# A change to a kernel

A Trainium2 kernel in raw Bass. Each change is traced through the code before it is run; then its result is given, and at the end why.

## The inputs

From the reference program:

~~~python
kernel_name = 'mk_flamingo_gated_d1_seqx_r8_1b50e6'
~~~

The reference program's inputs, by name, type and shape:

~~~text
x: float32 [32, 64, 256]
ctx_2048: float32 [32, 64, 256]
mask_BxSx4224_bf0: bool [32, 64, 528]
g_xattn: float32 [1]
g_ffn: float32 [1]
L0_xattn_wq: float32 [256, 256]
L0_xattn_wk: float32 [256, 256]
L0_xattn_wv: float32 [256, 256]
L0_xattn_wo: float32 [256, 256]
L0_ffn_gate_w: float32 [8, 256]
L0_ffn_expert_fc1: float32 [8, 176, 256]
L0_ffn_expert_fc2: float32 [8, 176, 256]
L0_ffn_expert_proj: float32 [8, 256, 176]
L0_ffn_shared_fc1: float32 [704, 256]
L0_ffn_shared_fc2: float32 [704, 256]
L0_ffn_shared_proj: float32 [256, 704]
L0_ffn_shared_gate_w: float32 [1, 256]
~~~

## The kernel

This version passes the check below. Parts that the changes do not touch are left out, as marked.

~~~python
from contextlib import ExitStack
import concourse.bass as bass
from concourse import mybir
P = 128
N_TOK, D = 2048, 256
KD = D // P
SEQ = 64
CH = 512
N_CH = N_TOK // CH
TPC = CH // P
N_T = N_TOK // P
N_E, TOP = 8, 2
# ... lines 13 to 36 left out
SW_HEAD = SW_W - SW_TAIL
SW_PIECE = SW_HEAD // (N_CH - 1)
# ... lines 39 to 78 left out
def build(nc, x, ctx_t, wa, sw, ew, rw, gates, consts, rconsts, out):
    with ExitStack() as stack:
# ... lines 81 to 127 left out
        KEEP = WK[:, 3704:3704 + N_E * (TPC + 1)]
# ... lines 129 to 143 left out
        st1 = sb("ln1_stats", [P, TPC, 6], F32)
# ... lines 145 to 165 left out
        B = [stack.enter_context(nc.psum_tensor(f"bank{i}", [P, 512], F32)) for i in range(8)]
# ... lines 167 to 185 left out
        a_xt, a_ct, a_qk, a_v, a_exp, a_pt, a_x2t, a_lg = map(
            sem, ("a_xt", "a_ct", "a_qk", "a_v", "a_exp", "a_pt", "a_x2t", "a_lg"))
        v_st1, v_mv1, v_xn, v_xt, v_qk, v_v, v_mx, v_pt = map(
            sem, ("v_st1", "v_mv1", "v_xn", "v_xt", "v_qk", "v_v", "v_mx", "v_pt"))
        v_rd, v_x2, v_st2, v_mv2, v_x2t, v_lg = map(
            sem, ("v_rd", "v_x2", "v_st2", "v_mv2", "v_x2t", "v_lg"))
        g_var1, g_rs1, g_var2, g_rs2, g_ct = map(sem, ("g_var1", "g_rs1", "g_var2", "g_rs2", "g_ct"))
        v_keep, a_xn, a_xn2, g_pw1, g_pw2 = map(sem, ("v_keep", "a_xn", "a_xn2", "g_pow1", "g_pow2"))
        v_r, v_sh, a_r, a_gs, v_oh, p_r, v_pos, v_eid = map(
            sem, ("v_route", "v_shift", "a_route", "a_gate", "v_onehot", "p_route", "v_pos", "v_eid"))
# ... lines 196 to 202 left out
        LAST = N_CH - 1
        LAST_FIRST = (LAST,) + tuple(range(LAST))
        E_STEPS = SLOT_TILES + 2
        def e_steps(step):
            for s in range(E_STEPS):
                step(s, s % 4, s // 4)
        def live(s, back):
            return 0 <= s - back < SLOT_TILES
        def rows_bank(t):
            return B[2 + t] if t < 2 else B[t % 2]
        def first_bank(c, p):
            return B[6 + p] if c == 1 else B[p]
        def pair(s, j):
            return 2 * ((j + (s < PRE)) % 2)
        def at_least(eng, semaphore, n):
            if n > 0:
                eng.wait_ge(semaphore, n)
        @block.sync
        def _(sp):
            def load_x(c):
                sp.dma_start(XNR[:, c * TPC:(c + 1) * TPC, :], x[c]).then_inc(d_x[c], 16)
            def load_sw(n):
                sp.dma_start(STF, sw[:, n * SW_PIECE:(n + 1) * SW_PIECE]).then_inc(d_sw, 16)
            def load_ctx(c):
                sp.wait_ge(a_ct, c)
                sp.wait_ge(g_ct, c)
                sp.dma_start(CR, ctx_t[c]).then_inc(d_ct, 16)
            for p in range(2):
                sp.dma_start(XNR[:, 2 * p:2 * p + 2, :], x[0][:, 2 * p:2 * p + 2, :]).then_inc((d_x[0], d_x0)[p], 16)
            for i in range(3):
# ... lines 233 to 240 stand in the diff
            sp.wait_ge(wa_hi, 4)
            sp.wait_ge(wa_lo, 4)
            load_sw(0)
            for c in range(N_CH):
                if c == 1:
                    sp.wait_ge(zeroed, 1)
                    sp.dma_start(xs_d[VOID:VOID + P, :], PADROW[:]).then_inc(d_zero, 16)
                    for j in range(TPC):
                        sp.dma_start(y2_t[0, LAST][:, j, :], PADROW[:, 0:D]).then_inc(d_zero, 16)
                if c + 2 < N_CH:
                    if c > 0:
                        load_x(c + 2)
                    load_ctx(c + 2)
                if c < LAST:
                    sp.wait_ge(sw_hi, c + 1)
                    sp.wait_ge(sw_lo, c + 1)
                    if c + 1 < LAST:
                        load_sw(c + 1)
                    else:
                        for i in range(2):
                            sp.dma_start(ST[:, i, :], sw[:, SW_HEAD + i * 1024:SW_HEAD + (i + 1) * 1024]).then_inc(d_sw, 16)
                if c == LAST:
                    sp.wait_ge(v_x2, 4 * c + 2)
                    sp.dma_start(y2_t[1, c][:, 0:2, :], XB[:, 0:2, :]).then_inc(d_x2, 16)
                    sp.wait_ge(v_x2, 4 * c + 4)
                    sp.dma_start(y2_t[1, c][:, 2:4, :], XB[:, 2:4, :]).then_inc(d_x2_end, 16)
                else:
                    sp.wait_ge(v_x2, 4 * c + 4)
                    sp.dma_start(y2_t[1, c], XB).then_inc(d_x2, 16)
            sp.wait_ge(sw_hi, SW_PIECES)
# ... lines 271 to 326 left out
            at = (LAST - 1) * TPC
            sp.dma_start(out_c[LAST - 1][:, 0:2, :], XNR[:, at:at + 2, :]).then_inc(d_out, 16)
# ... lines 329 to 333 left out
        def _(pe):
            def chain(dst, pairs, waits=()):
                for n, (a, b) in enumerate(pairs):
                    for at, semaphore, count in waits:
                        if at == n:
# ... lines 339 to 341 left out
            def transposed(bank, tiles, done):
                for n, src in enumerate(tiles):
                    for k in range(KD):
                        o = k * 2 * P + n * P
                        last = nc.tensor.transpose(bank[:, o:o + P], src[:, k * P:(k + 1) * P], ident)
                last.then_inc(done, 1)
            def first_norm(c, p):
                if c > 1:
                    pe.wait_ge(v_pt, 4 * c - 5 + p)
                elif c == 1:
                    pe.wait_ge(v_qk, 3 + p)
                if c == 0:
                    pe.wait_ge(v_xn, 2 * p + 2)
                else:
                    pe.wait_ge(a_xn, 4 * c - 4 + 2 * p + 2)
                transposed(first_bank(c, p), [XA[:, 2 * p + n, :] for n in range(2)], p_xt)
            def project(c, i):
                w, m = i // 2, i % 2
                if c == 0:
                    bank, waits = B[(2, 3, 6, 7)[i]], []
                else:
                    bank, waits = B[3], [(0, v_qk, 4 * c + i)]
                order = [(k, a, b) for k in range(KD) for a, b in THREE]
                if c == 0:
                    order = [(k, a, b) for a, b in ((0, 0), (1, 0), (0, 1)) for k in range(KD)]
                if i == 0:
                    waits = waits + [(0, a_xt, 2 * c + 2), (4 if c == 0 else 1, v_xt, 2 * c + 2)]
                if c == 0 and m == 0:
                    waits = waits + [(0, wa_hi, w + 1), (2, wa_lo, w + 1)]
                last = chain(bank[:],
                             [(WA[a][:, w, k, m * P:(m + 1) * P], XNT[c % 2][b][:, k, :]) for k, a, b in order],
                             waits)
                last.then_inc(p_qk, 1)
            def scores(c, j):
                q, keys = QT[c % 2], KC[c % 2]
                waits = [(0, a_exp, ring(4 * c, j))]
                if j == 0:
                    waits += [(0, v_qk, 4 * c + 4), (0, g_ct, c + 1)]
                last = chain(B[4 + j % 2][:, 0:2 * P],
                             [(q[a][:, m, j * P:(j + 1) * P], keys[b][:, m, j, :, :].rearrange("p x n -> p (x n)"))
                              for m in range(KD) for a, b in THREE], waits)
                last.then_inc(p_sc, 1)
            def values(c, j):
                xnt, keys = XNT[c % 2], KC[c % 2]
                for x, (src, w) in enumerate((([xnt[a][:, :, j * P:(j + 1) * P] for a in range(2)], WVO),
                                              ([keys[a][:, :, j, OLD, :] for a in range(2)], [w[:, 3] for w in WA]))):
                    last = chain(B[2][:, x * D:(x + 1) * D],
                                 [(src[a][:, k, :], w[b][:, k, :]) for k in range(KD) for a, b in THREE],
                                 [(0, v_v, 4 * c + j)] if x == 0 else ())
                last.then_inc(p_v, 1)
            def probs_t(c, j):
                pe.wait_ge(a_exp, 4 * c + j + 1)
                if j == 0:
                    if c == 0:
                        pe.wait_ge(v_xt, 2)
                    elif c < LAST:
                        pe.wait_ge(v_xt, 2 * c + 3)
                    else:
                        pe.wait_ge(v_pt, 4 * c - 1)
                elif j == 1:
                    if c > 0:
                        pe.wait_ge(v_x2t, 2 * c - 1)
                    else:
                        pe.wait_ge(v_wvo, 1)
                elif j == 2:
                    if c > 0:
                        pe.wait_ge(v_x2t, 2 * c)
                    else:
                        pe.wait_ge(v_pt, 1)
                else:
                    pe.wait_ge(v_pt, 4 * c + 2)
                for x in range(2):
                    last = nc.tensor.transpose(B[j % 2][:, x * P:(x + 1) * P],
                                               PR[:, j % 2, x, :, :].rearrange("p s n -> p (s n)"), ident)
                last.then_inc(p_pt, 1)
            def attend(c, j):
                waits = [(0, a_pt, 4 * c + j + 1), (0, v_x2, 4 * c + j - 1),
                         (1, v_v, 4 * c + j + 1), (2, v_pt, 4 * c + j + 1)]
                if j < 2 and c == 0:
# ... lines 421 to 428 stand in the diff
            def second_norm(c, p):
                pe.wait_ge(a_xn2, 4 * c + 2 * p + 2)
                if c == LAST:
                    pe.wait_ge(a_exp, 4 * N_CH)
                elif p == 1:
                    pe.wait_ge(v_pt, 4 * c + 5)
                elif c + 1 < LAST:
                    pe.wait_ge(v_xt, 2 * c + 6)
                else:
                    pe.wait_ge(v_pt, 4 * c + 4)
                transposed(B[4 + p] if c == LAST else B[1 - p], [XN[:, c * TPC + 2 * p + n, :] for n in range(2)], p_x2t)
            def router(c):
                waits = [(0, v_x2t, 2 * c + 2), (0, rw_lo, 1), (0, v_x2, 4 * min(c + 1, LAST) + (1 if c < LAST else 4))]
                last = chain(B[6][0:RW_COLS, :],
                             [(RW[:, k, :], XT[b][:, c, k, :]) for k in range(KD) for b in range(2)], waits)
                last.then_inc(p_rt, 1)
            def logits(c):
                pe.wait_ge(a_lg, c + 1)
                pe.wait_ge(v_x2, 4 * c + 6 if c < LAST else 4 * c + 4)
                if c == LAST:
                    pe.wait_ge(v_pos, LAST)
                for j in range(TPC):
                    last = nc.tensor.transpose(B[7][:, j * 2 * RW_LO:j * 2 * RW_LO + RW_ROWS], LGT[:, j * P:(j + 1) * P],
                                               ident[0:RW_ROWS, 0:RW_ROWS])
                last.then_inc(p_lg, 1)
            def route(c):
                bank, o = (B[1], 0) if c == LAST else (B[7], D)
                pe.wait_ge(v_oh, c + 1)
                pe.wait_ge(d_rc, 16)
                if c > 0:
                    pe.wait_ge(v_pos, c)
                if c == LAST:
                    pe.wait_ge(v_h, 4)
                else:
                    pe.wait_ge(v_x2, 4 * (c + 2))
                nc.tensor.matmul(bank[:, o:o + N_E * TPC], RC[:, R_TRI:R_TRI + P], SX[:, :, 1:TPC + 1], start=True, stop=False)
                last = nc.tensor.matmul(bank[:, o:o + N_E * TPC], RC[:, R_TRI + P:R_TRI + 2 * P], CUM[:, :, 0:TPC],
                                        start=False, stop=True)
                if c == LAST:
                    last = nc.tensor.matmul(bank[:, o + N_E * TPC:o + N_E * (TPC + 1)], RC[:, R_TRI + P:R_TRI + 2 * P],
                                            CUM[:, :, TPC], start=True, stop=True)
                last.then_inc(p_r, 1)
            def warm(n):
                for _ in range(n):
                    nc.tensor.transpose(B[5][:, 0:P], ident, ident)
            def fc(s, j, halves=(0, 1)):
                for i in halves[:2 if j < S_FULL else 1]:
                    last = chain(B[pair(s, j) + i][:],
                                 [(SFC[a][:, k, 2 * j + i, :], XT[b][:, s, k, :]) for k in range(KD) for a, b in THREE],
                                 [(0, v_h, 6 * s + j - 1)] if i == 0 else ())
                if halves[-1] == 1 and (s, j) != (0, 0) or (s, j, halves[0]) == (0, 0, 0):
                    last.then_inc(p_fc, 1)
# ... lines 481 to 489 stand in the diff
            for m in range(KD):
                last = chain(B[1][:, m * D:(m + 1) * D],
                             [(WA[a][:, 2, k, m * P:(m + 1) * P], WA[b][:, 3, k, :]) for k in range(KD) for a, b in THREE],
                             [(1, wa_lo, 4)] if m == 0 else ())
            last.then_inc(p_vo, 1)
            scores(0, 0)
            scores(0, 1)
            pe.wait_ge(v_wvo, 1)
            pe.wait_ge(a_wvo, 1)
            values(0, 0)
            first_norm(1, 0)
            first_norm(1, 1)
            probs_t(0, 0)
            scores(0, 2)
            probs_t(0, 1)
            values(0, 1)
            attend(0, 0)
            project(1, 0)
            scores(0, 3)
            attend(0, 1)
            project(1, 1)
            values(0, 2)
            probs_t(0, 2)
            project(1, 2)
            attend(0, 2)
            values(0, 3)
            probs_t(0, 3)
# ... lines 517 to 527 stand in the diff
                    project(c + 1, 0)
                if c > 0:
                    second_norm(c - 1, 0)
                scores(c, 2)
                attend(c, 0)
                values(c, 1)
                if c > 1:
                    route(c - 2)
                if c > 0:
                    second_norm(c - 1, 1)
                probs_t(c, 1)
                if c < LAST:
                    project(c + 1, 1)
                scores(c, 3)
                attend(c, 1)
                if c > 0:
                    router(c - 1)
                values(c, 2)
                probs_t(c, 2)
                if c > 0:
# ... lines 548 to 559 stand in the diff
                attend(c, 3)
            def pj(s, j):
                full = j < S_FULL
                if full:
                    parts = [(SH[a][:, j % 2, :], SPJ[b][:, j, :]) for a, b in THREE]
                else:
                    parts = [(SH[0][:, j % 2, :], SPJ[b][:, j, :]) for b in range(2)]
                for t in range(TPC):
                    if t == 2 and (s, j) == (PRE, 0):
                        pe.wait_ge(e_y, SLOT_TILES)
                    for n, (h, w) in enumerate(parts):
                        if (s, j, t, n) == (0, 0, TPC - 1, 0):
                            pe.wait_ge(v_lg, N_CH)
                        if t == 0 and n == 0:
                            pe.wait_ge(a_hh, 6 * s + j + 1)
                        if t == 0 and n == (2 if full else 0):
                            pe.wait_ge(v_hl, 6 * s + j + 1)
                        if j == 0 and n == 0 and 0 < s < LAST:
                            pe.wait_ge(v_z, 4 * s - 3 + t)
                        last = nc.tensor.matmul(B[4 + t][:, 0:D], h[:, t * P:(t + 1) * P], w, start=(j == 0 and n == 0),
                                                stop=(j == S_FULL and n == len(parts) - 1))
                    if (s, j) == (LAST, S_FULL):
                        last.then_inc(p_end, 1)
                    if (s, j) == (PRE - 1, S_FULL) and t < TPC - 1:
                        last.then_inc(p_pre, 1)
                if (s, j) != (LAST, S_FULL):
                    last.then_inc(p_pj, 1)
            pe.wait_ge(sw_hi, LAST)
            pe.wait_ge(sw_lo, LAST)
            pe.wait_ge(v_v, 4 * N_CH)
            fc(0, 0, (0,))
            fc(0, 1)
            route(LAST - 1)
# ... lines 593 to 601 left out
            def blocks(ahead):
                order = [(s, j) for s in range(PRE) for j in range(S_BLK)]
                for n in range(ahead, len(order) + 2):
# ... lines 605 to 614 left out
                    if n < len(order):
                        if order[n] == (1, 0):
                            route(LAST)
# ... lines 618 to 687 left out
        def _(act):
# ... lines 689 to 722 left out
            def project_hi(c, i):
                bank = B[(2, 3, 6, 7)[i]] if c == 0 else B[3]
                act.wait_ge(p_qk, 4 * c + i + 1)
                at_least(act, p_sc, 4 * c - 4)
                if i < 2:
                    copy(QT[c % 2][0][:, i, :], bank[:], scale=D ** -0.5).then_inc(a_qk, 1)
                else:
                    copy(KC[c % 2][0][:, i - 2, :, NEW, :], bank[:].rearrange("p (j n) -> p j n", j=TPC)).then_inc(a_qk, 1)
# ... lines 731 to 734 left out
            def exps(c, j):
# ... lines 736 to 743 left out
                last.then_inc(a_exp, 1)
# ... lines 745 to 758 left out
            def shared_tail_hi(i):
                act.wait_ge(d_sw, 16 * (LAST + 2))
                at = SW_HEAD + i * 1024
                copy(SW[0][:, at:at + 1024], ST[:, i, :]).then_inc(sw_hi, 1)
# ... lines 763 to 921 left out
            at = (LAST - 1) * TPC + 2
            act.wait_ge(v_c2, 2 * N_CH)
            act.dma_start(out_c[LAST - 1][:, 2:4, :], XNR[:, at:at + 2, :]).then_inc(d_out, 16)
# ... lines 925 to 928 left out
        def _(dve):
            def sub(dst, src, hi):
                return nc.vector.tensor_tensor(dst, src, hi.bitcast(F32), ALU.subtract)
            def ln1_stats(c, tiles=range(TPC)):
                done = c + 2
                if c == 0:
                    done = tiles[0] // 2 + 1
                    dve.wait_ge((d_x[0], d_x0)[tiles[0] // 2], 16)
                else:
                    dve.wait_ge(d_x[c], 16)
                    dve.wait_ge(g_rs1, c + 1)
                for j in tiles:
                    last = nc.vector.bn_stats(st1[:, j, :], XNR[:, c * TPC + j, :])
                last.then_inc(v_st1, 1)
                dve.wait_ge(v_st1, done)
                for j in tiles:
                    last = nc.vector.bn_aggr(mv1[:, j, :], st1[:, j, :])
                last.then_inc(v_mv1, 1)
                if c == 0:
                    dve.wait_ge(v_mv1, done)
                    nc.vector.tensor_scalar(rs1[:, tiles[0]:tiles[0] + 2], mv1[:, tiles[0]:tiles[0] + 2, 1], EPS, None, ALU.add)\
                        .then_inc(g_var1, 1)
# ... lines 951 to 955 left out
            def first_lo(c, p):
                dve.wait_ge(a_xt, 2 * c + p + 1)
                at = slice(p * 2 * P, (p + 1) * 2 * P)
                sub(XNT[c % 2][1][:, :, at], first_bank(c, p)[:].rearrange("p (k n) -> p k n", k=KD), XNT[c % 2][0][:, :, at]).then_inc(v_xt, 1)
            def project_lo(c, i):
                bank = B[(2, 3, 6, 7)[i]] if c == 0 else B[3]
                q, keys = QT[c % 2], KC[c % 2]
                dve.wait_ge(a_qk, 4 * c + i + 1)
                if i < 2:
                    nc.vector.scalar_tensor_tensor(out=q[1][:, i, :], in0=bank[:], scalar=D ** -0.5, in1=q[0][:, i, :].bitcast(F32),
                                                   op0=ALU.mult, op1=ALU.subtract).then_inc(v_qk, 1)
                else:
                    sub(keys[1][:, i - 2, :, NEW, :], bank[:].rearrange("p (j n) -> p j n", j=TPC),
                        keys[0][:, i - 2, :, NEW, :]).then_inc(v_qk, 1)
# ... lines 970 to 983 left out
            def residual(c, j):
                if j % 2 == 0:
                    dve.wait_ge(a_exp, 4 * c + j + 2)
                    nc.vector.reciprocal(rden[:, j:j + 2], den[:, j:j + 2]).then_inc(v_rd, 2)
                    dve.wait_ge(v_rd, 4 * c + j + 2)
                if j == 0:
                    at_least(dve, d_x2, 16 * c)
                    at_least(dve, a_xn2, 4 * c)
                dve.wait_ge(p_av, 4 * c + j + 1)
                nc.vector.scalar_tensor_tensor(out=XB[:, j, :], in0=B[6 + j % 2][:, 0:D],
                                               scalar=rden[:, j:j + 1], in1=XNR[:, c * TPC + j, :],
                                               op0=ALU.mult, op1=ALU.add).then_inc(v_x2, 1)
                dve.wait_ge(v_x2, 4 * c + j + 1)
                nc.vector.bn_stats(st2[:, j, :], XB[:, j, :]).then_inc(v_st2, 1)
# ... lines 998 to 1003 left out
            def second_lo(c, p):
                dve.wait_ge(a_x2t, 2 * c + p + 1)
                at = slice(p * 2 * P, (p + 1) * 2 * P)
                sub(XT[1][:, c, :, at], (B[4 + p] if c == LAST else B[1 - p])[:].rearrange("p (k n) -> p k n", k=KD), XT[0][:, c, :, at]).then_inc(v_x2t, 1)
# ... lines 1008 to 1016 left out
            NB = N_E * TPC
# ... lines 1018 to 1023 left out
            def constants(at, n):
                return RC[:, at:at + N_E * n].rearrange("p (e t) -> p e t", e=N_E)
            def shifted(c):
                t = slice(c * TPC, (c + 1) * TPC)
                dve.wait_ge(v_lg, c + 1)
                step(nc.vector.reduce_max(RS[:, 0, 0:TPC], LG[:, t, 0:N_E], AX_X))
                nc.vector.tensor_tensor(te(0), LG[:, t, 0:N_E], over_e(RS[:, 0, 0:TPC]), ALU.subtract).then_inc(v_sh, 1)
            def two_best(c):
                dve.wait_ge(a_r, c + 1)
                step(nc.vector.reduce_sum(RS[:, 1, 0:TPC], te(1), AX_X))
                step(nc.vector.reciprocal(RS[:, 2, 0:TPC], RS[:, 1, 0:TPC]))
                step(nc.vector.tensor_tensor(te(2), te(1), over_e(RS[:, 2, 0:TPC]), ALU.mult))
                for j in range(TPC):
                    ins = nc.vector.max(V8[:, c * TPC + j, :], te(2)[:, j, :])
                step(ins)
                for j in range(TPC):
                    ins = nc.vector.max_index(I8[:, c * TPC + j, :], V8[:, c * TPC + j, :], te(2)[:, j, :])
                step(ins)
                best = RS[:, 3, :].rearrange("p (i t) -> p i t", i=TOP)
                step(nc.vector.tensor_copy(best, I8[:, c * TPC:(c + 1) * TPC, 0:TOP].rearrange("p t i -> p i t")))
            def counts(c):
                best = RS[:, 3, :].rearrange("p (i t) -> p i t", i=TOP)
                if c == 0:
                    dve.wait_ge(d_rc, 16)
                for i in range(TOP):
                    step(nc.vector.tensor_tensor(et(3 + i), constants(R_IOTA, TPC),
                                                 best[:, i, :].unsqueeze(1).broadcast_to([P, N_E, TPC]), ALU.is_equal))
                step(nc.vector.tensor_tensor(SX[:, :, 1:TPC + 1], et(3), et(4), ALU.add))
                nc.vector.tensor_tensor_scan(out=CUM.rearrange("p e j -> p (e j)"), data0=RC[:, R_SCAN:R_SCAN + N_E * (TPC + 1)],
                                             data1=SX.rearrange("p e j -> p (e j)"), initial=0.0, op0=ALU.mult, op1=ALU.add)\
                    .then_inc(v_oh, 1)
            def slots(c):
                dve.wait_ge(p_r, c + 1)
                at = B[7][:, D:D + NB].rearrange("p (e t) -> p e t", e=N_E)
                if c == LAST:
                    nc.vector.tensor_copy(KEEP, B[1][:, 0:N_E * (TPC + 1)]).then_inc(v_keep, 1)
                    dve.wait_ge(v_keep, 1)
                    at = KEEP[:, 0:NB].rearrange("p (e t) -> p e t", e=N_E)
                best = RS[:, 3, :].rearrange("p (i t) -> p i t", i=TOP)
                inside = RS[:, 4, :].rearrange("p (i t) -> p i t", i=TOP)
                t = slice(c * TPC, (c + 1) * TPC)
                for i in range(TOP):
                    step(nc.vector.tensor_tensor(et(5 + i), et(3 + i), at, ALU.mult))
                    step(nc.vector.reduce_sum(inside[:, i, :], et(5 + i).rearrange("p e t -> p t e"), AX_X))
                step(nc.vector.tensor_scalar(PAY[:, :, t, 1].rearrange("p i t -> p t i"), V8[:, t, 0:TOP], TG[:, 1:2], None, ALU.mult))
                step(nc.vector.scalar_tensor_tensor(out=POS[:, :, t], in0=best, scalar=float(CAP), in1=inside,
                                                    op0=ALU.mult, op1=ALU.add))
                nc.vector.tensor_copy(SX[:, :, 0], CUM[:, :, TPC]).then_inc(v_pos, 1)
            def tile_table(part):
                n, cum, coef, end = (RS[0:1, i, :] for i in (5, 6, 7, 0))
                count = KEEP[0:1, NB:NB + N_E]
                if part == 0:
                    table_head(n, cum, coef, end, count)
                elif part == 1:
                    table_expert(cum)
                else:
                    table_row(coef)
            def table_head(n, cum, coef, end, count):
                step(nc.vector.tensor_tensor(end, count, RC[0:1, R_BASE:R_BASE + N_E], ALU.add))
                step(nc.vector.tensor_copy(ENDI[:], end))
                big = ROWS[:, 0:N_E * N_T].rearrange("p (e t) -> p e t", e=N_E)
                step(nc.vector.tensor_tensor(big, count.unsqueeze(2).broadcast_to([1, N_E, N_T]),
                                             RC[0:1, R_THR:R_THR + N_E * N_T].rearrange("p (e t) -> p e t", e=N_E), ALU.is_gt))
                step(nc.vector.reduce_sum(n, big, AX_X))
                step(nc.vector.tensor_tensor_scan(out=cum, data0=RC[0:1, R_ONES:R_ONES + N_E], data1=n, initial=0.0,
                                                  op0=ALU.mult, op1=ALU.add))
                step(nc.vector.tensor_scalar(coef, n, -float(P), float(CAP), ALU.mult, ALU.add))
# ... lines 1091 to 1101 left out
                step(nc.vector.tensor_tensor(ROF[:, 0:SLOT_TILES], ROF[:, 0:SLOT_TILES], RC[0:1, R_ROW:R_ROW + SLOT_TILES], ALU.add))
                step(nc.vector.tensor_scalar(ROF[:, 0:SLOT_TILES], ROF[:, 0:SLOT_TILES], float(VOID), None, ALU.min))
                nc.vector.tensor_copy(ROFI[:, 0:SLOT_TILES], ROF[:, 0:SLOT_TILES]).then_inc(v_eid, 1)
            def shared_gate():
                dve.wait_ge(a_gs, 1)
                step(nc.vector.tensor_scalar(GS[:], GS[:], 1.0, 0.5, ALU.add, ALU.mult))
                step(nc.vector.tensor_scalar(GS[:], GS[:], TG[:, 1:2], None, ALU.mult))
            def weight_lo(w):
                dve.wait_ge(wa_hi, w + 1)
                src = ST[:, w // 2, (w % 2) * KD * D:(w % 2 + 1) * KD * D].rearrange("p (k n) -> p k n", k=KD)
                if w == 3:
                    nc.vector.scalar_tensor_tensor(out=WA[1][:, w, :, :], in0=src, scalar=TG[:, 0:1],
                                                   in1=WA[0][:, w, :, :].bitcast(F32),
                                                   op0=ALU.mult, op1=ALU.subtract).then_inc(wa_lo, 1)
                else:
                    sub(WA[1][:, w, :, :], src, WA[0][:, w, :, :]).then_inc(wa_lo, 1)
            nc.vector.memset(PADROW[:, 0:D], 0.0)
            nc.vector.memset(PADROW[:, D:D + 1], PAD)
            nc.vector.memset(PADROW[:, D + 1:ROW], 0.0).then_inc(zeroed, 1)
            nc.vector.memset(XN[:, :, D:ROW], 0.0)
            nc.vector.memset(SX, 0.0)
            nc.vector.memset(WK[:, 4608:5120], 0.0)
            ln1_stats(0, (0, 1))
            ln1_stats(0, (2, 3))
            ln1_apply(0)
            dve.wait_ge(d_const, 16)
            nc.vector.tensor_copy(PAY[:, :, :, 0], C[:, C_TOK:C_TOK + TOP * N_T].rearrange("p (i t) -> p i t", i=TOP))
            ln1_apply(1)
            weight_lo(0)
            first_lo(0, 0)
# ... lines 1132 to 1140 stand in the diff
            dve.wait_ge(a_wvo, 1)
            sub(WVO[1], B[1][:].rearrange("p (k n) -> p k n", k=KD), WVO[0]).then_inc(v_wvo, 1)
            def router_low():
                dve.wait_ge(rw_hi, 1)
                low = slice(RW_LO, RW_ROWS)
# ... lines 1146 to 1161 stand in the diff
            project_lo(1, 1)
            v_lo(0, 2)
            probs_lo(0, 2)
            project_lo(1, 2)
            residual(0, 2)
            v_lo(0, 3)
            probs_lo(0, 3)
            project_lo(1, 3)
            residual(0, 3)
            aggregate(0, 1)
            router_low()
            for c in range(1, N_CH):
                if 0 < c < LAST:
                    first_lo(c + 1, 0)
                row_max(c, 0)
                if 0 < c < LAST:
                    first_lo(c + 1, 1)
                row_max(c, 1)
                if c > 1:
                    two_best(c - 2)
                v_lo(c, 0)
                probs_lo(c, 0)
                if c > 1:
                    counts(c - 2)
                if c < LAST:
                    project_lo(c + 1, 0)
                if c > 0:
# ... lines 1189 to 1196 stand in the diff
                probs_lo(c, 1)
                if c < LAST:
                    project_lo(c + 1, 1)
                row_max(c, 3)
                residual(c, 1)
# ... lines 1202 to 1207 stand in the diff
                    logits(c - 1)
# ... lines 1209 to 1219 stand in the diff
            counts(LAST - 1)
            def shared_tail_lo(i):
                at = SW_HEAD + i * 1024
                dve.wait_ge(sw_hi, LAST + i + 1)
                sub(SW[1][:, at:at + 1024], ST[:, i, :], SW[0][:, at:at + 1024]).then_inc(sw_lo, 1)
            def combine(n):
                c = LAST_FIRST[n // 2]
                dve.wait_ge(d_y[0][c], 16)
                dve.wait_ge(d_y[1][c], 16)
                t = slice(c * TPC + n % 2 * 2, c * TPC + n % 2 * 2 + 2)
                nc.vector.tensor_tensor(XNR[:, t, :], Y2[0][:, t, :], Y2[1][:, t, :], ALU.add).then_inc(v_c2, 1)
            def s_mult(s, j):
                rows = P if j < S_FULL else S_REST
                h2 = B[pair(s, j) + 1][0:rows, :] if j < S_FULL else B[pair(s, j)][S_REST:2 * S_REST, :]
                dve.wait_ge(a_th, 6 * s + j + 1)
                at_least(dve, v_hl, 6 * s + j - 1)
                if (s, j) == (0, 0):
                    dve.wait_ge(d_x2, 16 * N_CH)
                    dve.wait_ge(a_xn2, 4 * LAST + 2)
                if (s, j) == (0, 1):
                    dve.wait_ge(d_x2_end, 16)
                    dve.wait_ge(a_xn2, 4 * N_CH)
                nc.vector.tensor_tensor(SHF[0:rows, j % 2, :], STH[0:rows, j % 2, :], h2, ALU.mult).then_inc(v_h, 1)
            def s_lo(s, j):
                rows = P if j < S_FULL else S_REST
                dve.wait_ge(a_hh, 6 * s + j + 1)
                lo = SH[1][:, j % 2, :] if j < S_FULL else SH[0][S_REST:2 * S_REST, j % 2, :]
                sub(lo, SHF[0:rows, j % 2, :], SH[0][0:rows, j % 2, :]).then_inc(v_hl, 1)
            def expert_weights(n):
                dve.wait_ge(ew_hi, n + 1)
# ... lines 1250 to 1289 left out
            for s in range(PRE):
                for j in range(S_BLK):
# ... lines 1292 to 1297 left out
                    if (s, j) == (0, 2):
                        slots(LAST - 1)
# ... lines 1300 to 1311 left out
                    if (s, j) == (0, 5):
                        shared_gate()
                        slots(LAST)
# ... lines 1315 to 1340 left out
        def _(pool):
# ... lines 1342 to 1352 left out
            def rstd1(c):
# ... lines 1354 to 1356 left out
                elif c > 1:
                    pool.wait_ge(a_xn, 4 * c - 4)
                rstd(mv1, rs1, nb1, 0, TPC, g_var1, g_pw1, g_rs1, c + 2)
            def rstd2(c, p):
                pool.wait_ge(v_mv2, 2 * c + p + 1)
                if c > 0:
                    pool.wait_ge(a_xn2, 4 * c - 2 + 2 * p)
                rstd(mv2, rs2, nb2, 2 * p, 2 * p + 2, g_var2, g_pw2, g_rs2, 2 * c + p + 1)
            def cached_lo(c):
                pool.wait_ge(a_ct, c + 1)
                keys = KC[c % 2]
                for k in range(KD):
                    for j in (0, 2):
                        last = nc.gpsimd.tensor_tensor(keys[1][:, k, j:j + 2, OLD, :],
                                                       CR[:, k, j * P:(j + 2) * P].rearrange("p (j n) -> p j n", j=2),
                                                       keys[0][:, k, j:j + 2, OLD, :].bitcast(F32), ALU.subtract)
                last.then_inc(g_ct, 1)
            pool.wait_ge(d_const, 16)
            def scatter(c, i):
                t = slice(c * TPC, (c + 1) * TPC)
                pool.wait_ge(v_pos, c + 1)
                at_least(pool, d_sc[c], 16 * TPC * i)
                nc.gpsimd.tensor_tensor(XN[:, t, D:D + 2], PAY[:, i, t, :], XN[:, t, D + 2:D + 4], ALU.add).then_inc(g_pay, 1)
                paid[0] += 1
                pool.wait_ge(g_pay, paid[0])
                for n in range(c * TPC, (c + 1) * TPC):
                    nc.gpsimd.indirect_dma_start(out=xs_d, out_offset=bass.IndirectOffsetOnAxis(ap=POS[:, i, n:n + 1], axis=0),
                                                 in_=XN[:, n, :], in_offset=None).then_inc(d_sc[c], 16)
            paid = [0]
            rstd1_first(0)
            rstd1_first(1)
            cached_lo(0)
            rstd1(1)
            for c in range(N_CH):
                if c > 0:
# ... lines 1392 to 1400 stand in the diff
                    pool.wait_ge(sw_hi, c + 1)
                    for q in range(4):
                        at = slice(q * SW_PIECE // 4, (q + 1) * SW_PIECE // 4)
# ... lines 1404 to 1411 stand in the diff
                for i in range(TOP):
                    scatter(c, i)
            pool.wait_ge(d_x2, 16 * N_CH)
            pool.wait_ge(d_x2_end, 16)
            pool.wait_ge(d_zero, 16 * (1 + TPC))
            pool.wait_ge(d_z, 16 * PRE)
            for n in range(SLOT_TILES):
                pool.wait_ge(e_ix, n + 1)
                pool.wait_ge(e_y, n + 1)
                nc.gpsimd.indirect_dma_start(out=y2_d, out_offset=bass.IndirectOffsetOnAxis(ap=IX[:, n:n + 1], axis=0),
                                             in_=EY[:, n % 4, :], in_offset=None,
                                             compute_op=ALU.add).then_inc(d_ey[n % 4], 16)
def own_keys(bank, b):
    rows = bank[b * SEQ:(b + 1) * SEQ, 0:2 * P]
    return rows.rearrange("p (x s n) -> p x s n", x=2, s=2)[:, :, b, :]
def layout(inputs):
    import numpy as np
    a = {k: np.asarray(v) for k, v in inputs.items()}
    f = np.float32
    def rows(w):
        return np.ascontiguousarray(w.T.reshape(KD, P, -1).transpose(1, 0, 2))
    x = a["x"].reshape(N_CH, TPC, P, D).transpose(0, 2, 1, 3)
    ctx = a["ctx_2048"].reshape(N_TOK, D)
    ctx_t = ctx.reshape(N_CH, CH, KD, P).transpose(0, 3, 2, 1)
    w = {n: a[f"L0_xattn_w{n}"] for n in "qkvo"}
    wa = np.stack([rows(w["q"]), rows(w["k"]), rows(w["v"].T), rows(w["o"])], 1).reshape(P, WA_W)
    fc1, fc2 = a["L0_ffn_shared_fc1"], a["L0_ffn_shared_fc2"]
    blocks = []
    for j in range(S_BLK):
        r = slice(j * P, min((j + 1) * P, F_S))
# ... lines 1442 to 1490 left out
~~~

## The check

Each version is built for the chip and then run in the instruction-level simulator with its race detector on. The run must end, and the outputs must be finite and agree with the reference within bounds. A version can fail by a data race, a semaphore race, a deadlock, NaN or inf, wrong values, a read of memory that it has not written, or a refusal by the build. The simulator fills memory that was never written with NaN and refuses most reads of bytes that still belong to an earlier tile.

## Change 1, to the kernel above

~~~diff
--- before.py
+++ after.py
@@ -233,8 +233,8 @@
                 at = (0, 512, 1024)[i]
                 to = (512, 1024, 2048)[i]
                 sp.dma_start(STF_ALL[:, at:to], wa[:, at:to]).then_inc(d_wa[i], 16)
+            load_x(1)
             sp.dma_start(CR, ctx_t[0]).then_inc(d_ct, 16)
-            load_x(1)
             load_ctx(1)
             sp.dma_start(RC, rconsts).then_inc(d_rc, 16)
             load_x(2)
@@ -421,8 +421,6 @@
                     waits = waits + [(0, v_xt, 3 + j)]
                 if j >= 2 and c > 0:
                     waits = waits + [(0, a_lg, c) if j == 2 else (0, v_lg, c)]
-                if j == 1 and c > 1:
-                    waits = waits + [(0, v_pos, c - 1)]
                 last = chain(B[6 + j % 2][:, 0:D],
                              [(PT[a][:, j % 2, x, :], VO[b][:, j, x, :]) for x in range(2) for a, b in THREE], waits)
                 last.then_inc(p_av, 1)
@@ -481,9 +479,8 @@
             pe.wait_ge(d_const, 16)
             warm(10)
             first_norm(0, 0)
-            warm(4)
             first_norm(0, 1)
-            warm(4)
+            warm(3)
             for i in range(4):
                 project(0, i)
             pe.wait_ge(wa_hi, 4)
@@ -517,11 +514,17 @@
             project(1, 3)
             attend(0, 3)
             for c in range(1, N_CH):
-                if 0 < c < LAST:
+                if c == 1:
                     first_norm(c + 1, 0)
+                    scores(c, 0)
                     first_norm(c + 1, 1)
-                scores(c, 0)
-                scores(c, 1)
+                    scores(c, 1)
+                else:
+                    if c < LAST:
+                        first_norm(c + 1, 0)
+                        first_norm(c + 1, 1)
+                    scores(c, 0)
+                    scores(c, 1)
                 values(c, 0)
                 probs_t(c, 0)
                 if c < LAST:
@@ -548,12 +551,15 @@
                     logits(c - 1)
                 if c < LAST:
                     project(c + 1, 2)
-                attend(c, 2)
+                if c != LAST - 1:
+                    attend(c, 2)
                 values(c, 3)
                 probs_t(c, 3)
                 if c < LAST:
                     project(c + 1, 3)
-                else:
+                if c == LAST - 1:
+                    attend(c, 2)
+                if c == LAST:
                     pe.wait_ge(sw_hi, 1)
                     pe.wait_ge(sw_lo, 1)
                     fc(0, 0, (1,))
@@ -1132,9 +1138,9 @@
             first_lo(0, 1)
             weight_lo(1)
             ln1_stats(1)
-            project_lo(0, 0)
             weight_lo(2)
             weight_lo(3)
+            project_lo(0, 0)
             project_lo(0, 1)
             project_lo(0, 2)
             project_lo(0, 3)
@@ -1146,16 +1152,16 @@
                 sub(RW[:, :, low], RWF[:, :, low], RW[:, :, 0:N_E + 1]).then_inc(rw_lo, 1)
             row_max(0, 0)
             row_max(0, 1)
-            ln1_stats(2)
             v_lo(0, 0)
             probs_lo(0, 0)
             first_lo(1, 0)
             first_lo(1, 1)
             row_max(0, 2)
+            ln1_stats(2)
             v_lo(0, 1)
             probs_lo(0, 1)
+            project_lo(1, 0)
             residual(0, 0)
-            project_lo(1, 0)
             row_max(0, 3)
             residual(0, 1)
             aggregate(0, 0)
@@ -1189,8 +1195,6 @@
                     second_lo(c - 1, 0)
                 row_max(c, 2)
                 residual(c, 0)
-                if c > 1:
-                    slots(c - 2)
                 v_lo(c, 1)
                 if c > 0:
                     second_lo(c - 1, 1)
@@ -1202,6 +1206,8 @@
                 aggregate(c, 0)
                 if c + 2 < N_CH:
                     ln1_stats(c + 2)
+                if c > 1:
+                    slots(c - 2)
                 v_lo(c, 2)
                 probs_lo(c, 2)
                 if c > 0:
@@ -1209,11 +1215,14 @@
                     shifted(c - 1)
                 if c < LAST:
                     project_lo(c + 1, 2)
-                residual(c, 2)
+                if c != LAST - 1:
+                    residual(c, 2)
                 v_lo(c, 3)
                 probs_lo(c, 3)
                 if c < LAST:
                     project_lo(c + 1, 3)
+                if c == LAST - 1:
+                    residual(c, 2)
                 residual(c, 3)
                 aggregate(c, 1)
             two_best(LAST - 1)
@@ -1392,9 +1401,11 @@
                     rstd2(c - 1, 1)
                 if c < LAST:
                     cached_lo(c + 1)
+                if c == LAST:
+                    scatter(c - 3, 1)
+                rstd2(c, 0)
                 if c > 1:
                     scatter(c - 2, 0)
-                rstd2(c, 0)
                 if c + 2 < N_CH:
                     rstd1(c + 2)
                 if c < LAST:
@@ -1404,8 +1415,6 @@
                         to = slice(c * SW_PIECE + at.start, c * SW_PIECE + at.stop)
                         last = nc.gpsimd.tensor_tensor(SW[1][:, to], STF[:, at], SW[0][:, to].bitcast(F32), ALU.subtract)
                     last.then_inc(sw_lo, 1)
-                if 1 < c < LAST:
-                    scatter(c - 2, 1)
             rstd2(LAST, 1)
             scatter(LAST - 2, 1)
             for c in (LAST - 1, LAST):
~~~

### Trace

1. The hunks, in order.
 - sync: `load_x(1)` moves ahead of the `CR` load (`XNR`, `CR`, `d_x[1]`, `d_ct`).
 - `attend`: the wait `(0, v_pos, c - 1)` at j == 1, c > 1 goes (bank `B[7]`).
 - PE start: fewer `warm` transposes (`B[5]`).
 - PE loop: at c == 1, `scores(1, 0)` sits between the two `first_norm` calls (`B[0]`, `B[1]`, `B[4]`, `B[5]`).
 - PE loop: at c == 2, `attend(2, 2)` moves behind `project(3, 3)` (`B[6]`, `p_av`).
 - DVE start: `project_lo(0, 0)` follows `weight_lo(2)` and `weight_lo(3)`.
 - DVE chunk 0: `ln1_stats(2)` moves down; `project_lo(1, 0)` precedes `residual(0, 0)`.
 - DVE loop: `slots(c - 2)` moves from before `v_lo(c, 1)` to after `residual(c, 1)` and `aggregate(c, 0)` (`B[7]` read, `v_pos`).
 - DVE loop: `residual(2, 2)` moves behind `project_lo(3, 3)`.
 - Pool: `rstd2(c, 0)` goes before `scatter(c - 2, 0)`; `scatter(0, 1)` moves from c == 2 to c == 3.

2. Sync hunk. Could a count be met by the wrong load? `d_x[1]` is a semaphore of its own and `CR` still uses `d_ct` in the order ctx 0, ctx 1. Neither issue waits on the other load. Closed.

3. Warm hunk. `warm` writes `B[5]` with no increment. PE is in order, so `scores(0, 1)` into `B[5]` comes later on the same engine. No count changes.

4. PE at c == 1. The order is first_norm(2,0), scores(1,0), first_norm(2,1), scores(1,1). `scores(1, 0)` waits `v_qk` 8, from `project_lo(1, 3)`, and `g_ct` 2. `project(1, 3)` is already issued. On DVE `project_lo(1, 3)` precedes the loop and `first_lo(2, 0)`. `first_norm(2, 1)` waits `v_pt` 4*2-5+1 = 4, from `probs_lo(0, 3)`, also before the loop. No cycle on the printed side. The banks differ: `B[0]`/`B[1]` against `B[4]`/`B[5]`.

5. PE and DVE at c == 2, j == 2. PE now runs values(2,3), probs_t(2,3), project(3,3), attend(2,2), attend(2,3). DVE runs probs_lo(2,3), project_lo(3,3), residual(2,2), residual(2,3). Does anything before `attend(2, 2)` need `residual(2, 2)`? `probs_t(2, 3)` waits `v_pt` 10, from `probs_lo(2, 1)`; `project(3, 3)` waits `v_qk` 15, from `project_lo(3, 2)`. Neither needs it. `attend(2, 2)` waits `v_x2` 9 and `v_pt` 11, both earlier on DVE. Its PT slot 0 is not rewritten by tile 3, which uses slot 1. `p_av` still rises in j order. No cycle is found; the ACT loop is left out.

6. DVE start and chunk 0. `weight_lo(3)` waits `wa_hi` 4; whether ACT reaches that without `v_qk` stands in omitted lines, though the printed `project` for c == 0 asks no `v_qk`. `project_lo(1, 0)` needs `a_qk` 5, from `project(1, 0)`, issued after `attend(0, 0)` on PE, and `attend(0, 0)` waits only `v_v` 1, `v_pt` 1, `v_xt` 3 and `a_pt`; all these DVE increments come before. `attend(0, 1)` asks `v_x2` 0. `ln1_stats(2)` waits `g_rs1` 3 from `rstd1(1)`. No printed cycle.

7. Data of the moved `slots(c - 2)`. `et(3)`, `et(4)` and `RS[:, 3]` come from `two_best` and `counts` earlier in the same trip. `shifted(c - 1)`, which writes `te(0)`, comes after `slots` still. `SX[:, :, 0]` is written before the next `counts`. `route(c - 2)` on PE waits `v_pos` c-2, given in the previous trip: at c = 3, `route(1)` waits 1, from `slots(0)` at c = 2. Closed.

8. Pool. At c = 2: `rstd2(2, 0)` waits `v_mv2` 5, from `aggregate(2, 0)`, which precedes `slots(0)`; then `scatter(0, 0)` waits `v_pos` 1. At c = 3: `scatter(0, 1)` waits `d_sc[0]` 64, then `rstd2(3, 0)`, `scatter(1, 0)`, later `scatter(1, 1)`. `paid[0]` counts at build in issue order. Each half of each chunk is scattered once. Placing `rstd2` first matches DVE's new order and avoids a wait on the later `slots`.

9. Bank 7, attend side. `slots` reads `at = B[7][:, D:D + NB]` twice, once per i. With the wait gone, does `attend(c, 1)`, writing `B[7][:, 0:D]`, overlap it? DVE order is now residual(c,1) and then slots(c-2). `residual(c, 1)` waits `p_av` 4c+2, which `attend(c, 1)` raises on its last matmul. So the read follows the write. Its first matmul clears accumulate bits in the bank, not the data, by the Trainium skill's PSUM page, so the route columns survive. This neighbour closes.

10. Bank 7, next PE writer. After `attend(c, 1)` come router(c-1) (`B[6]`), values(c,2) (`B[2]`), probs_t(c,2) (`B[0]`) and `logits(c - 1)`, which transposes into `B[7][:, j * 2 * RW_LO:...]`. Is it held until `slots(c - 2)` has read? It waits `a_lg` c and `v_x2` 4(c-1)+6 = 4c+2. The `v_pos` wait stands only under `if c == LAST` of its own argument, so not for `logits(1)` or `logits(2)`. At c = 2, `v_x2` 10 is raised by `residual(2, 1)`, which formerly came after `slots(0)` on DVE and therefore covered it. Now `slots(0)` follows it, with `aggregate(2, 0)` between them.

11. Could another wait order it? `router(1)` asks `v_x2t` 4, `v_x2` 9. `values(2, 2)` asks `v_v` 10, from `v_lo(2, 1)`. `probs_t(2, 2)` asks `a_exp` 11 and `v_x2t` 4; the row maxima and `second_lo(1, 1)` all precede `slots(0)`. The first DVE increments after `slots(0)` are `v_pos` 1, `v_v` 11 and `v_pt` 11; PE asks the last two first in `values(2, 3)` and `attend(2, 2)`, behind `logits(1)`. `v_pos` is asked by `route(1)` at c = 3. The ACT path to `a_lg` 2 is left out; its input is `p_rt` from `router(1)`. No printed edge orders the pair. At c = 3, `logits(2)` against `slots(1)` repeats it with `v_x2` 14.

12. Do disjoint columns excuse it? The same partitions of one bank are touched by PE writing and DVE reading. The PSUM page says two engines on one bank and quadrant collide even at disjoint columns, so guarding goes by bank. The removed attend wait served exactly this, for columns 0:256 against 256 on.

13. Weighing. No deadlock is found, and the values would be right if DVE is quick. The fault is the lost order between `slots(c - 2)` reading `B[7]` and `logits(c - 1)` writing it, first at c = 2. It is possible on timing and unordered on paper. The residual doubt is an edge through omitted ACT lines, or a detector that does not flag disjoint columns. Forecast: a race on PSUM bank 7.

Verdict before the run: it fails with a data race (chance of passing: 30 in 100).

### Result

The version failed with a data race.

~~~text
PsumBankConflict: PSUM bank conflict (core 0): PE WRITE(bank7) and the earlier DVE READ(bank7) both use PSUM bank 7, partitions 0-31, and nothing orders them: the earlier instruction is DVE instruction #176 and engine PE is only synchronized with DVE instructions through #172.
Prior Instruction I-5728 : DVE TensorTensor wait:S[p_route]>=1 out=[dt.float32@work_set+3232:[[6400, 128], [1, 32]]] in=[dt.float32@work_set+3168:[[6400, 128], [1, 32]], dt.float32@bank7_set+256:[[512, 128], [1, 32]]] op=AluOpType.mult  update:S[v_route]++1
Current Instruction I-1221 :  PE Matmult wait:S[v_x2]>=10 out=[dt.float32@bank7_set:[[512, 128], [1, 41]]] in=[dt.float32@consts_sb_set:[[211, 41], [1, 41]], dt.float32@work_set+4096:[[6400, 41], [1, 128]]] start_tensor_calc=True stop_tensor_calc=True is_transpose=True tile_size=(64, 128) tile_position=(0, 0) 
~~~

## Trying a fix

Steps 10 and 11 found this fault: the DVE READ is the first `et(5 + i)` multiply of `slots(0)`, `B[7]` from column 256. The PE WRITE is the 41-column transpose of `logits(1)`, whose `v_x2` 10 precedes that read. `logits(2)` with `v_x2` 14 is alike.

~~~diff
--- before.py
+++ after.py
@@ -444,6 +444,6 @@
                 pe.wait_ge(a_lg, c + 1)
                 pe.wait_ge(v_x2, 4 * c + 6 if c < LAST else 4 * c + 4)
-                if c == LAST:
-                    pe.wait_ge(v_pos, LAST)
+                if c > 0:
+                    pe.wait_ge(v_pos, c)
                 for j in range(TPC):
                     last = nc.tensor.transpose(B[7][:, j * 2 * RW_LO:j * 2 * RW_LO + RW_ROWS], LGT[:, j * P:(j + 1) * P],
~~~

`logits(1)` now waits for `slots(0)` and `logits(2)` for `slots(1)`, while `logits(3)` keeps its count of 3. Each `slots` needs `route` and `attend(c, 1)`, both ahead of `logits` on PE, so no printed cycle appears. The moved `slots` and its place in DVE order remain. The risk is a cycle through left-out ACT or DVE lines, or another race from the many moves that this one hid. Chance of passing: 82 in 100.

The patched version passed the check.

The run bears out the cause: one `v_pos` wait in `logits` was enough, and no cycle or hidden race appeared, though the version was not run on a chip. The patch cures the fault. `v_pos` rises only at the end of `slots`, so `logits(1)` and `logits(2)` also wait out steps after the last `B[7]` read. The same wait in `router(c)` would also order the pair, but would hold `router` too.

## Why change 1 failed

The deciding rule comes from the Trainium skill's PSUM page: a TensorE write and a VectorE read of one bank and quadrant collide even at disjoint columns, raising an error and mostly returning wrong reads. In the passing kernel `slots(c - 2)` preceded `residual(c, 1)`, so the `v_x2` wait of `logits(c - 1)` covered the read. The removed wait of `attend(c, 1)` for `v_pos` c - 1 covered it too, since `attend(c, 1)` precedes `logits(c - 1)` on PE. That wait could not stay with the moved `slots(c - 2)`, which now follows `residual(c, 1)` and so needs `attend(c, 1)` first. A chip would be harmed whenever the two overlap in time (not run).

The trace in hindsight. Steps 10 and 11 decided it and hold. The first result settles both doubts of step 13: no edge through the omitted ACT lines orders the pair, and disjoint columns are flagged. Steps 5 and 6 rested in part on left-out ACT lines, and the patched version's pass bears out that there is no deadlock. The failing run did not reach the repeat at c = 3 in its message; the patched version orders it with `v_pos` 2.

To carry over. When a PSUM read moves later on its engine, recheck every later access by another engine to the same bank and quadrant, disjoint columns included: a wait on a neighbouring instruction's semaphore covers the read only while the read is issued before that instruction.
